# A change to a kernel

A Trainium2 kernel in raw Bass. Each change is traced through the code before it is run; then its result is given, and at the end why.

## The inputs

From the reference program:

~~~python
kernel_name = 'mk_decoder_preln_d1_seqx_r4_54d5a9'
~~~

The reference program's inputs, by name, type and shape:

~~~text
x: float32 [128, 128, 256]
ctx_1024: float32 [128, 128, 256]
L0_attn_Wq: float32 [256, 64]
L0_attn_bq: float32 [64]
L0_attn_Wk: float32 [256, 64]
L0_attn_bk: float32 [64]
L0_attn_Wv: float32 [256, 64]
L0_attn_bv: float32 [64]
L0_attn_Wg: float32 [256, 64]
L0_attn_bg: float32 [64]
L0_attn_Wo: float32 [64, 256]
L0_attn_bo: float32 [256]
L0_xattn_Wq: float32 [256, 256]
L0_xattn_bq: float32 [256]
L0_xattn_Wk: float32 [256, 256]
L0_xattn_bk: float32 [256]
L0_xattn_Wv: float32 [256, 256]
L0_xattn_bv: float32 [256]
L0_xattn_Wo: float32 [256, 256]
L0_xattn_bo: float32 [256]
L0_ffn_attention_mask: float32 [4, 1, 1024, 1024]
L0_ffn_position_ids: int32 [4, 1024]
L0_ffn_router_w: float32 [256, 1]
L0_ffn_router_b: float32 [1]
L0_ffn_wq: float32 [256, 256]
L0_ffn_wk: float32 [256, 256]
L0_ffn_wv: float32 [256, 256]
L0_ffn_wo: float32 [256, 256]
L0_ffn_w1: float32 [256, 1024]
L0_ffn_w2: float32 [1024, 256]
L0_ffn_ln1: float32 [256]
L0_ffn_ln2: float32 [256]
~~~

## The kernel

This version passes the check below. Parts that the changes do not touch are left out, as marked.

~~~python
from contextlib import ExitStack
import numpy as np
import concourse.bass as bass
from concourse import mybir
F32 = mybir.dt.float32
BF16 = mybir.dt.bfloat16
I32 = mybir.dt.int32
U32 = mybir.dt.uint32
ALU = mybir.AluOpType
ACT = mybir.ActivationFunctionType
AX = mybir.AxisListType
P = 128
D = 256
DC = D // P
KV = 64
LN_EPS = 1e-5
def need(eng, sem, value):
    if isinstance(value, int) and value <= 0:
        return
    eng.wait_ge(sem, value)
# ... lines 21 to 24 left out
        for parity in range(2):
# ... lines 26 to 28 left out
def run_skewed(eng, units, lead, tail, body, drain=1):
# ... lines 30 to 35 left out
        for parity in range(2):
# ... lines 37 to 41 left out
class Chain:
    def __init__(self, eng, sem, base, value=0):
        self.eng, self.sem, self.base, self.n = eng, sem, base, value
    def step(self, instruction):
        instruction.then_inc(self.sem, 1)
        self.n += 1
        return self.n
# ... lines 49 to 52 left out
def gla_phase(nc, units, hbm, x_all, ident, load_after):
    with ExitStack() as ctx:
        sb = lambda name, shape, dt=F32: ctx.enter_context(nc.sbuf_tensor(name, shape, dt))
        ps = lambda name, shape, dt=F32: ctx.enter_context(nc.psum_tensor(name, shape, dt))
        sem = lambda name: ctx.enter_context(nc.semaphore(name))
        w_qkg = sb("g_w_qkg", [P, 3, DC, KV])
        w_v = sb("g_w_v", [P, DC, KV])
        w_o = sb("g_w_o", [KV + 1, D])
        b_qkg = sb("g_b_qkg", [P, 3])
        nb_kg = sb("g_nb_kg", [P, 2])
        b_v = sb("g_b_v", [P, 2, KV])
        mask_far = sb("g_mask_far", [P, P])
        mask_near = sb("g_mask_near", [P, 5, P], I32)
        mhalf = sb("g_mhalf", [P, 2])
# ... lines 67 to 76 left out
        XW = 4 * P + 6 * 2 * P
        X = sb("g_X", [P, 2, XW])
# ... lines 79 to 138 left out
        block = ctx.enter_context(nc.Block())
        @block.sync
        def _(sp):
            x_src = hbm["x"].rearrange("b t d -> t b d")
            def body(u, parity, last):
                need(sp, x_dma[parity], (u - parity) * 8)
                sp.dma_start(x_all[:, bass.ds(u * 2, 2), :], x_src[:, bass.ds(u * 2, 2), :]).then_inc(x_dma[parity], 16)
                if isinstance(u, int) and u == 0:
                    load_consts(sp)
            run_units(sp, units, 0, body)
            load_after(sp)
        LEAD, TAIL = 4, 4
        @block.gpsimd
        def _(eng):
# ... lines 153 to 156 left out
            def rstd_of(u, parity):
# ... lines 158 to 188 left out
        def _(eng):
            def norm_of(u, parity):
                need(eng, hT_ps, u - 1)
                eng.wait_ge(rstd_done, u + 1)
                for r in range(2):
                    last = eng.activation(hn[:, parity, r, :], x_all[:, u * 2 + r, :], ACT.Identity,
                                          bias=shift[:, parity, r:r + 1], scale=rstd[:, parity, r:r + 1])
                last.then_inc(hn_done, 1)
# ... lines 197 to 213 left out
            def body(i, parity, on):
                if on(3):
                    norm_of(i + 3, 1 - parity)
                if isinstance(i, int) and i == -2:
                    eng.wait_ge(w_dma, NW)
                    eng.activation(nb_kg[:], b_qkg[:, 1:3], ACT.Copy, scale=-1.0).then_inc(setup_a, 1)
# ... lines 220 to 228 left out
        def _(eng):
# ... lines 230 to 234 left out
            def v_of(u, parity):
                eng.wait_ge(q_done, u + 1)
                need(eng, O_ps, u - 1)
                eng.tensor_tensor(v[:, parity], psP[:, 3 * P:4 * P].rearrange("p (b n) -> p b n", b=2), b_v[:], ALU.add).then_inc(v_done, 1)
            def gates_of(u, parity):
# ... lines 240 to 242 left out
                eng.reciprocal(X[:, parity, P:3 * P], ekg[:, parity, :]).then_inc(gates_done, 1)
            def gated_query_of(u, parity):
                eng.wait_ge(gates_done, u + 1)
                eng.wait_ge(q_done, u + 1)
                eng.tensor_tensor(X[:, parity, 0:P], X[:, parity, 3 * P:4 * P], X[:, parity, 2 * P:3 * P], ALU.mult).then_inc(qg_done, 1)
            def level_of(u, parity, k):
# ... lines 249 to 260 left out
                eng.tensor_tensor(o, a, f, ALU.mult).then_inc(level_done if k < 5 else X_done, 1)
            def stats_of(u, parity, load_parity):
                eng.wait_ge(x_dma[load_parity], (u - load_parity) * 8 + 16)
                need(eng, stats_done, u)
                settle(eng, dve_tally)
                for r in range(2):
                    last = eng.bn_stats(stats[:, r, :], x_all[:, u * 2 + r, :])
                last.then_inc(bn_done, 1)
            def mean_of(u, parity):
                eng.wait_ge(bn_done, u + 1)
                need(eng, hn_done, u - 1)
                settle(eng, dve_tally)
                for r in range(2):
                    last = eng.bn_aggr(mv[:, parity, r, :], stats[:, r, :])
                last.then_inc(stats_done, 1)
            def mask_of(u, parity, k):
                out = A[:, parity]
                if k == 0:
                    eng.wait_ge(L_ps, u + 1)
                    need(eng, O_ps, u - 1)
                    eng.tensor_tensor(out, psL[:, :, 0, 0:P], mask_far[:].unsqueeze(1).broadcast_to([P, 2, P]), ALU.mult).then_inc(mask_step, 1)
# ... lines 282 to 285 left out
                eng.copy_predicated(out, mask_near[:, k - 1, :].unsqueeze(1).broadcast_to([P, 2, P]), tile).then_inc(mask_step if k < 5 else A_done, 1)
            def residual_of(u):
                eng.wait_ge(W_ps, u + 1)
                eng.tensor_tensor(x_all[:, bass.ds(u * 2, 2), :], psW[:].rearrange("p (b d) -> p b d", b=2),
                                  x_all[:, bass.ds(u * 2, 2), :], ALU.add).then_inc(x1_done, 1)
            def body(i, parity, on):
                other = 1 - parity
# ... lines 293 to 312 left out
        def _(eng):
# ... lines 314 to 338 left out
            def levels(u, parity):
# ... lines 340 to 342 left out
                def pair(r, query, key, s, t, out):
                    rows = slice(r * KV, (r + 1) * KV)
# ... lines 345 to 366 left out
            def project_out(u, parity):
                eng.wait_ge(oT_done, u + 1)
                need(eng, x1_done, u)
                for r in range(2):
                    last = eng.matmul(psW[:, r * D:(r + 1) * D], oT[:, parity, r, :], w_o[:], start=True, stop=True)
                last.then_inc(W_ps, 1)
# ... lines 373 to 385 left out
            run_skewed(eng, units, LEAD, TAIL, body)
HEADS = 16
HD = D // HEADS
VW = HD + 1
def xattn_weights(nc, ctx, hbm):
    W = {name: ctx.enter_context(nc.sbuf_tensor("a_" + name, shape, F32)) for name, shape in (
        ("w_q", [P, DC, D]), ("w_k", [P, DC, D]), ("w_v", [P, DC, D]), ("w_o", [P, DC, D]),
# ... lines 393 to 405 stand in the diff
    return W, load
def xattn_phase(nc, units, hbm, W, x_all, ident, ln3_mean, ln3_rstd, ln3_dot, loads_after):
    with ExitStack() as ctx:
# ... lines 409 to 416 stand in the diff
        ctx_in = sb("a_ctx", [P, 2, 2, D])
        stats = sb("a_stats", [P, 2, 6])
# ... lines 419 to 424 left out
        qz = sb("a_qz", [P, 2, 2, DC, 2, P])
        kT = sb("a_kT", [P, 2, DC, 2, P])
# ... lines 427 to 433 stand in the diff
        oT = sb("a_oT", [P, 2, DC, P])
        stats3 = sb("a_stats3", [P, 2, 6])
        mv3 = sb("a_mv3", [P, 2, 2])
        vare3 = sb("a_vare3", [P, 2])
        prod = sb("a_prod", [P, 2, D])
# ... lines 439 to 446 stand in the diff
        pool_tally = sem("a_pool_tally")
        setup_v = sem("a_setup_v")
# ... lines 449 to 468 left out
        k_ps = sem("a_k_ps")
        v_ps = sem("a_v_ps")
# ... lines 471 to 479 stand in the diff
        oT_done = sem("a_oT_done")
        wo_ps = sem("a_wo_ps")
# ... lines 482 to 484 left out
        block = ctx.enter_context(nc.Block())
        @block.sync
        def _(sp):
            c_src = hbm["ctx_1024"].rearrange("b t d -> t b d")
            def body(u, parity, last):
                need(sp, cT_ps, u - 1)
                sp.dma_start(ctx_in[:, parity], c_src[:, bass.ds(u * 2, 2), :]).then_inc(ctx_dma[parity], 16)
# ... lines 492 to 498 stand in the diff
            def rstd_of(u):
                eng.wait_ge(stats_done, u + 1)
                need(eng, hn_done, u)
                settle(eng, pool_tally)
# ... lines 503 to 516 stand in the diff
                eng.tensor_tensor(rows, rows, b_o[:].unsqueeze(1).broadcast_to([P, 2, D]), ALU.add).then_inc(bo_done, 1)
            def join(u, r):
                eng.wait_ge(parts_done, u * 2 + r + 1)
                eng.tensor_tensor(parts[:, 0], parts[:, 0], parts[:, 1], ALU.add).then_inc(joined, 1)
            def rstd3_of(u):
# ... lines 522 to 524 left out
                eng.tensor_scalar(vare3[:], mv3[:, :, 1], 1.0, LN_EPS, ALU.mult, ALU.add).then_inc(vare3_done, 1)
                eng.wait_ge(vare3_done, u + 1)
                eng.tensor_tensor(ln3_rstd[:, bass.ds(u * 2, 2)], vare3[:], mhalf[:], ALU.pow).then_inc(rstd3_done, 1)
            def route(u):
                eng.wait_ge(x2_done, 2 * u + 2)
                need(eng, dot_done, u)
# ... lines 531 to 549 stand in the diff
            eng.wait_ge(setup_v, 1)
            def rows_turned(u):
                eng.wait_ge(hT_ps, u + 1)
                need(eng, q_ps, u)
                eng.activation(hT[:], psA[:].rearrange("p (c b t) -> p c b t", c=DC, b=2), ACT.Copy).then_inc(hT_done, 1)
            def context_turned(u):
                eng.wait_ge(cT_ps, u + 1)
                need(eng, v_ps, u)
# ... lines 558 to 565 stand in the diff
                                              ACT.Identity, bias=qb_cols[:, odd, ch:ch + 1], scale=odd_scale[:, odd:odd + 1])
# ... lines 567 to 582 stand in the diff
                need(eng, oT_done, row * 2)
                for odd in range(2):
                    for what in range(2):
                        half = odd ^ what
# ... lines 587 to 607 stand in the diff
            eng.wait_ge(w_dma, NW)
# ... lines 609 to 614 stand in the diff
                need(eng, stats_done, u)
                for r in range(2):
                    last = eng.bn_stats(stats[:, r, :], x_all[:, u * 2 + r, :])
                last.then_inc(bn_done, 1)
            def mean_of(u):
                eng.wait_ge(bn_done, u + 1)
                need(eng, hn_done, u)
                settle(eng, dve_tally)
                for r in range(2):
                    last = eng.bn_aggr(mv[:, r, :], stats[:, r, :])
                last.then_inc(stats_done, 1)
            def norm_of(u):
                eng.wait_ge(stats_done, u + 1)
                need(eng, hT_ps, u)
                eng.wait_ge(rstd_done, u + 1)
                for r in range(2):
                    last = eng.tensor_scalar(hn[:, r, :], x_all[:, u * 2 + r, :], mv[:, r, 0:1],
# ... lines 632 to 641 stand in the diff
                for r in range(2):
                    for odd in range(2):
                        heads = v1[:, parity, r].rearrange("p (n k) m -> p n k m", k=2)[:, :, odd, odd * HD:(odd + 1) * HD]
                        own = lambda t: t.rearrange("p (n k i) -> p n k i", k=2, i=HD)[:, :, odd, :]
                        last = eng.tensor_tensor(heads, own(psB[:, r * D:(r + 1) * D]), own(b_v[:]), ALU.add)
                last.then_inc(v_done, 1)
            def normalise(u, r, ch):
# ... lines 649 to 657 left out
                eng.tensor_tensor(oT[:, r, ch, :], parts[:, 0, 0, ch * P:(ch + 1) * P], rden[:, ch, :], ALU.mult).then_inc(oT_done, 1)
            def residual(u, r):
                eng.wait_ge(wo_ps, u * 2 + r + 1)
                eng.wait_ge(bo_done, u + 1)
                row = x_all[:, u * 2 + r, :]
                eng.tensor_tensor(row, psC[:, r * D:(r + 1) * D], row, ALU.add).then_inc(x2_done, 1)
            def stats3_of(u):
                eng.wait_ge(x2_done, u * 2 + 2)
                need(eng, mean3_done, u)
                settle(eng, dve_tally)
                for r in range(2):
                    last = eng.bn_stats(stats3[:, r, :], x_all[:, u * 2 + r, :])
                last.then_inc(bn3_done, 1)
            def mean3_of(u):
                eng.wait_ge(bn3_done, u + 1)
                need(eng, kept_done, u)
                need(eng, vare3_done, u)
                settle(eng, dve_tally)
                for r in range(2):
                    last = eng.bn_aggr(mv3[:, r, :], stats3[:, r, :])
                last.then_inc(mean3_done, 1)
            def keep_of(u):
                eng.wait_ge(mean3_done, u + 1)
                eng.tensor_copy(ln3_mean[:, bass.ds(u * 2, 2)], mv3[:, :, 0]).then_inc(kept_done, 1)
            def dot_of(u):
# ... lines 683 to 719 stand in the diff
            eng.wait_ge(w_dma, NW)
            eng.wait_ge(setup_v, 1)
            def turn_rows(u):
                eng.wait_ge(hn_done, u + 1)
                need(eng, q_done, u)
                for ch in range(DC):
                    for r in range(2):
                        last = eng.transpose(psA[:, (ch * 2 + r) * P:(ch * 2 + r + 1) * P], hn[:, r, ch * P:(ch + 1) * P], ident[:])
                last.then_inc(hT_ps, 1)
            def turn_context(u, parity):
                eng.wait_ge(ctx_dma[parity], (u - parity) * 8 + 16)
                need(eng, v_done, u)
                for ch in range(DC):
                    for r in range(2):
                        last = eng.transpose(psB[:, (ch * 2 + r) * P:(ch * 2 + r + 1) * P], ctx_in[:, parity, r, ch * P:(ch + 1) * P], ident[:])
                last.then_inc(cT_ps, 1)
# ... lines 736 to 741 left out
            def queries(u):
                eng.wait_ge(hT_done, u + 1)
                eng.wait_ge(k_done, u + 1)
                features(psA, w_q, hT).then_inc(q_ps, 1)
            def keys(u):
                eng.wait_ge(cT_done, u + 1)
                eng.wait_ge(hT_done, u + 1)
                features(psA, w_k, cT).then_inc(k_ps, 1)
            def values(u, r):
                eng.wait_ge(cT_done, u + 1)
                for ch in range(DC):
                    last = eng.matmul(psB[:, r * D:(r + 1) * D], cT[:, ch, r, :], w_v[:, ch, :], start=ch == 0, stop=ch == DC - 1)
# ... lines 754 to 783 stand in the diff
                    for q in range(4):
                        last = eng.matmul(psO[32 * q:32 * q + 32, (2 * odd + ch) * P:(2 * odd + ch + 1) * P],
                                          v1[:, parity, r, 8 * ch + 2 * q + odd, :], pT[:, r, q, 2 * ch + odd, :],
                                          start=True, stop=True, tile_position=(0, 32 * q))
                if ch == 1:
                    last.then_inc(pv_ps, 1)
            def project_out(u, r):
                eng.wait_ge(oT_done, (u * 2 + r) * 2 + 2)
                need(eng, x2_done, u * 2 + r)
# ... lines 793 to 825 stand in the diff
FF = 1024
FC = FF // P
# ... lines 828 to 832 left out
def route_weights(nc, ctx, hbm, tiles):
    W = {name: ctx.enter_context(nc.sbuf_tensor("r_" + name, shape, dt)) for name, shape, dt in (
        ("router", [P, D], F32), ("router_b", [P, 1], F32), ("iota_p", [P, 1], F32), ("own_slot", [P, 2], F32),
        ("pos_i", [P, 4], I32), ("pos_own", [P, tiles, 4], F32), ("inv_freq", [P, HD // 2], F32))}
    W["dma"] = ctx.enter_context(nc.semaphore("r_w_dma"))
    W["count"] = 7 * 16
    def load(sp):
        for n, name in (("iota_p", "iota_p"), ("own_slot", "own_slot"), ("pos_i", "positions"), ("pos_own", "pos_own"), ("inv_freq", "inv_freq")):
            sp.dma_start(W[n][:], hbm[name]).then_inc(W["dma"], 16)
        for n, name in (("router", "router"), ("router_b", "L0_ffn_router_b")):
            sp.dma_start(W[n][:], hbm[name].partition_broadcast(P)).then_inc(W["dma"], 16)
    return W, load
def route_phase(nc, hbm, rows, W, out, ln3_mean, ln3_dot, ident, scratch_idx):
    tiles = rows // ROWS_PER_TILE
    with ExitStack() as ctx:
        sb = lambda name, shape, dt=F32: ctx.enter_context(nc.sbuf_tensor(name, shape, dt))
        ps = lambda name, shape, dt=F32: ctx.enter_context(nc.psum_tensor(name, shape, dt))
        sem = lambda name: ctx.enter_context(nc.semaphore(name))
        router, router_b, iota_p, own_slot, pos_i, pos_own, inv_freq = (
            W[n] for n in ("router", "router_b", "iota_p", "own_slot", "pos_i", "pos_own", "inv_freq"))
        w_dma, NW = W["dma"], W["count"]
# ... lines 854 to 879 left out
        sel_done = sem("r_sel_done")
        pos_ps = sem("r_pos_ps")
        ang_done = sem("r_ang_done")
        block = ctx.enter_context(nc.Block())
        scratch_w = nc.dram_tensor("scratch_w", [rows * SLOTS], F32).ap()
        @block.sync
        def _(sp):
            sp.wait_ge(top_done, 1)
            sp.dma_start(scratch_idx.rearrange("(b r) -> b r", r=SLOTS), idx_f[:]).then_inc(scratch_out, 16)
            sp.dma_start(scratch_w.rearrange("(b r) -> b r", r=SLOTS), top[:]).then_inc(scratch_out, 16)
            sp.wait_ge(scratch_out, 32)
            sp.dma_start(idx_b[:], scratch_idx.partition_broadcast(P)).then_inc(scratch_in, 16)
            with nc.allow_non_contiguous_dma(reason="a slot on each partition"):
                sp.dma_start(idx_c[:], scratch_idx.rearrange("(i p) -> p i", p=P)).then_inc(scratch_in, 16)
                sp.dma_start(out["w_sel"][:], scratch_w.rearrange("(i p) -> p i", p=P)).then_inc(scratch_in, 16)
        @block.tensor
        def _(eng):
            eng.wait_ge(w_done, 1)
            eng.transpose(psW[:, 0:P], w_all[:], ident[:]).then_inc(wt_ps, 1)
            eng.wait_ge(top_done, 2)
            eng.transpose(psK[:, 0:P], keep[:], ident[:]).then_inc(keep_ps, 1)
# ... lines 901 to 905 left out
        def _(eng):
            eng.wait_ge(ang_done, 1)
            eng.activation(out["sin_cos"][:], ang[:], ACT.Sin)
        @block.vector
        def _(eng):
# ... lines 911 to 917 left out
            eng.tensor_scalar(w_all[:], w_all[:], router_b[:, 0:1], None, ALU.add).then_inc(w_done, 1)
# ... lines 919 to 953 left out
def ffn_weights(nc, ctx, hbm):
    W = {name: ctx.enter_context(nc.sbuf_tensor("f_" + name, shape, F32)) for name, shape in (
# ... lines 956 to 959 left out
    W["dma"] = ctx.enter_context(nc.semaphore("f_w_dma"))
    W["count"] = 5 * 16
    def load(sp):
        for n, name in (("outside", "outside"), ("odd_scale", "odd_scale"), ("own_rows", "own_rows"),
                        ("iota_p", "iota_p"), ("mhalf", "mhalf")):
            sp.dma_start(W[n][:], hbm[name]).then_inc(W["dma"], 16)
    return W, load
def ffn_phase(nc, hbm, rows, W, r_in, x_all, ident, scratch_idx, x_out):
    tiles = rows // ROWS_PER_TILE
    with ExitStack() as ctx:
        sb = lambda name, shape, dt=F32: ctx.enter_context(nc.sbuf_tensor(name, shape, dt))
        sem = lambda name: ctx.enter_context(nc.semaphore(name))
        W2 = 2
        w_q = sb("f_w_q", [P, DC, D])
        w_k = sb("f_w_k", [P, DC, D])
        w_v = sb("f_w_v", [P, DC, D])
        w_o = sb("f_w_o", [P, DC, D])
# ... lines 977 to 984 left out
        outside, odd_scale, own_rows, iota_p, mhalf = (
# ... lines 986 to 1001 left out
        qz = sb("f_qz", [P, W2, 2, DC, P])
        kT = sb("f_kT", [P, W2, DC, P])
# ... lines 1004 to 1009 left out
        ps = ctx.enter_context(nc.psum_tensor("f_ps", [P, W2, 4, 512], F32))
# ... lines 1011 to 1021 left out
        block = ctx.enter_context(nc.Block())
# ... lines 1023 to 1036 left out
        def _(sp):
            def slots_of(i):
                for w in range(W2):
                    used(sp, "sel_v", i, w)
                    sp.dma_start(idx_b[:, w, :], scratch_idx[bass.ds((i * W2 + w) * P, P)].partition_broadcast(P)).then_inc(idx_dma[w], 16)
# ... lines 1042 to 1050 left out
            sp.dma_start(mask[:], hbm["ffn_mask"]).then_inc(mask_dma, 16)
            for k in range(2):
                sp.dma_start(ln[:, k, :], hbm[f"L0_ffn_ln{k + 1}"].partition_broadcast(P)).then_inc(ln_dma, 16)
            sp.dma_start(iota_f[:], hbm["iota_f"]).then_inc(ln_dma, 16)
            for dst, name in ((w_q, "L0_ffn_wq"), (w_k, "L0_ffn_wk"), (w_v, "L0_ffn_wv"), (w_o, "ffn_wo_by_head"), (w_1, "L0_ffn_w1"), (w_2, "L0_ffn_w2")):
                sp.dma_start(dst[:], hbm[name].rearrange("(c p) n -> p c n", p=P)).then_inc(late_dma, 16)
# ... lines 1057 to 1060 left out
        def _(eng):
# ... lines 1062 to 1079 left out
        def _(eng):
# ... lines 1081 to 1096 left out
            def rows_turned(i):
                copy("hT_a", "hT_ps", i, lambda w: flat(hT, w), lambda w: bank(w, 2, 0, D))
# ... lines 1099 to 1127 left out
        def _(eng):
# ... lines 1129 to 1169 left out
            def body(i, last):
# ... lines 1171 to 1220 left out
                for w in range(W2):
                    done(eng, "wo_ps", i, w)
                    eng.tensor_tensor(flat(kT, w), bank(w, 2, 0, D), xs[:, w, :], ALU.add).then_inc(S["x1_v"], 1)
                for w in range(W2):
                    done(eng, "x1_v", i, w)
                    eng.tensor_tensor_reduce(hn[:, w, :], flat(kT, w), flat(kT, w), 1.0, 0.0, ALU.mult, ALU.add, ss[:, w, 1:2]).then_inc(S["ss2_v"], 1)
                for w in range(W2):
                    done(eng, "ss2_v", i, w)
                    done(eng, "rs2_p", i, w)
                    eng.scalar_tensor_tensor(hn[:, w, :], flat(kT, w), rs[:, w, 1:2], ln[:, 1, :], ALU.mult, ALU.mult).then_inc(S["hn2_v"], 1)
# ... lines 1231 to 1233 left out
                for w in range(W2):
                    done(eng, "w2_ps", i, w)
                    used(eng, "scat_b_ps", i, w)
                    eng.tensor_tensor(xo[:, w, :], bank(w, 2, 0, D), flat(kT, w), ALU.add).then_inc(S["xo_v"], 1)
                    done(eng, "xo_v", i, w)
                    eng.tensor_scalar(xo[:, w, :], xo[:, w, :], r_in["w_sel"][:, bass.ds(tile(i, w), 1)], None, ALU.mult).then_inc(S["proc_v"], 1)
                for half, (ready, finished) in enumerate((("scat_a_ps", "end_a_v"), ("scat_b_ps", "end_v"))):
                    for w in range(W2):
# ... lines 1242 to 1245 left out
                        eng.tensor_tensor(x_rows, ps[:, w, 0:2].rearrange("p b n -> p (b n)"), x_rows, ALU.add).then_inc(S[finished], 1)
# ... lines 1247 to 1252 left out
        def _(eng):
# ... lines 1254 to 1279 left out
            def turn_rows(i):
                for w in range(W2):
                    done(eng, "hn_v", i, w)
                    used(eng, "xo_v", i, w)
                    turned(bank(w, 2, 0, D), hn[:, w, :]).then_inc(S["hT_ps"], 1)
            def body(i, last):
# ... lines 1286 to 1298 left out
                for w in range(W2):
# ... lines 1300 to 1303 left out
                    for q in range(4):
                        rows_q = slice(32 * q, 32 * q + 32)
                        for k in range(4):
                            ch, odd = k // 2, k % 2
# ... lines 1308 to 1314 left out
                for w in range(W2):
                    done(eng, "pt_v", i, w)
                    settle(eng, pe_tally)
                    for at in range(HEADS):
                        q, ch, odd = at // 4, at % 4 // 2, at % 2
# ... lines 1320 to 1324 left out
                    ins.then_inc(S["pv_ps"], 1)
                for w in range(W2):
                    done(eng, "o_v", i, w)
                    turned(bank(w, 1, 0, D), qz[:, w, 0].rearrange("p c s -> p (c s)")).then_inc(S["oT_ps"], 1)
# ... lines 1329 to 1373 left out
def program(nc, hbm, x_out):
    rows = hbm["x"].shape[0]
    tiles = rows // ROWS_PER_TILE
    with ExitStack() as ctx:
        sb = lambda name, shape: ctx.enter_context(nc.sbuf_tensor(name, shape, F32))
        x_all = sb("x_all", [P, rows, D])
        ident = sb("ident", [P, P])
        norm = sb("norm3", [P, rows, 2])
        routed = {
# ... lines 1383 to 1387 left out
        scratch_idx = nc.dram_tensor("scratch_idx", [rows * SLOTS], F32).ap()
        f_weights, load_f = ffn_weights(nc, ctx, hbm)
        with ExitStack() as until_routed:
            ln3_mean = until_routed.enter_context(nc.sbuf_tensor("ln3_mean", [P, rows], F32))
            ln3_dot = until_routed.enter_context(nc.sbuf_tensor("ln3_dot", [P, rows], F32))
            r_weights, load_r = route_weights(nc, until_routed, hbm, tiles)
            with ExitStack() as until_attended:
                a_weights, load_a = xattn_weights(nc, until_attended, hbm)
                gla_phase(nc, rows // 2, hbm, x_all, ident, load_a)
                xattn_phase(nc, rows // 2, hbm, a_weights, x_all, ident, ln3_mean, norm[:, :, 0], ln3_dot, (load_r, load_f))
            route_phase(nc, hbm, rows, r_weights, routed, ln3_mean, ln3_dot, ident, scratch_idx)
        ffn_phase(nc, hbm, rows, f_weights, routed, x_all, ident, scratch_idx, x_out)
def shape_constants(rows):
    i = np.arange(P)
    split = np.zeros((P, P), np.int64)
    for k in range(7):
        split[((i[:, None] ^ i[None, :]) >> k) > 0] = 1 << k
    before = i[:, None] < i[None, :]
    near = [(split == h) & before for h in (8, 4, 2, 1)] + [split == 0]
    own = i[:, None] // SLOTS % 2 == np.arange(2)[None, :]
    pos_own = np.zeros((P, rows // ROWS_PER_TILE, 4), np.float32)
    pos_own[:, 1:, 3] = 1.0
    pos_own[i, 0, np.minimum(i // SLOTS, 3)] = 1.0
    k = np.arange(32)
    same = (k[None, :] // SLOTS == (i[:, None] // SLOTS) % 2) & (k[None, :] % SLOTS != SLOTS - 1)
    freq = (1.0 / np.float32(10000.0) ** (np.arange(0, HD, 2, dtype=np.float32) / np.float32(HD))).astype(np.float32)
    odd = (i // HD) % 2
    return {
        "ident": np.eye(P, dtype=np.float32),
        "mask_far": ((split >= 16) & before).astype(np.float32),
# ... lines 1418 to 1423 stand in the diff
        "own_rows": (i[:, None] // SLOTS == np.arange(ROWS_PER_TILE)[None, :]).astype(np.float32),
        "own_slot": own.astype(np.float32),
        "pos_own": pos_own,
        "outside": np.where(same, 0.0, -1e30).astype(np.float32),
        "inv_freq": np.ascontiguousarray(np.broadcast_to(freq[None, :], (P, HD // 2))),
    }
def laid_out(inputs):
    a = {k: np.asarray(v) for k, v in inputs.items()}
    rows = a["x"].shape[0]
# ... lines 1433 to 1444 left out
def kernel(**inputs):
# ... lines 1446 to 1449 left out
    hbm = {k: nc.dram_tensor(f"in_{k}", a.shape, mybir.dt.from_np(a.dtype), kind="ExternalInput").ap() for k, a in arrays.items()}
# ... lines 1451 to 1454 left out
~~~

## The check

Each version is built for the chip and then run in the instruction-level simulator with its race detector on. The run must end, and the outputs must be finite and agree with the reference within bounds. A version can fail by a data race, a semaphore race, a deadlock, NaN or inf, wrong values, a read of memory that it has not written, or a refusal by the build. The simulator fills memory that was never written with NaN and refuses most reads of bytes that still belong to an earlier tile. The race detector takes semaphore waits and drains, with what follows from them, as order. Queue order serves between TensorE's matmuls and transposes, except in the row-tile case below; on another engine it does not order a compute instruction's write after an earlier compute instruction's read, whatever the distance. It also counts as data races, when nothing orders them, two engines on one PSUM bank and 32-partition quadrant, reads included; two matmuls from different row tiles of one tiling mode into one bank and quadrant; and two Pool instructions in which different Q7 cores both read or both write the same 16 partitions, the cores being counted from each operand's start partition. A wait on an engine's compute instruction covers its earlier compute instructions. Most reads of SBUF or PSUM bytes last written under another tensor's name are refused, padding included.

## Change 1, to the kernel above

~~~diff
--- before.py
+++ after.py
@@ -393,13 +393,13 @@
         ("b_cols", [P, 2, DC]),
         ("odd_scale", [P, 2]),
         ("half_rows", [P, 2]),
-        ("mhalf", [P, 2]), ("b_v", [P, D]), ("b_o", [P, D]), ("router", [P, D]))}
+        ("mhalf", [P, 2]), ("b_v", [P, D]), ("b_o", [P, D]), ("router", [P, D]), ("head_sel", [P, 4]))}
     W["dma"] = ctx.enter_context(nc.semaphore("a_w_dma"))
-    W["count"] = 11 * 16
+    W["count"] = 12 * 16
     def load(sp):
         for n, name in (("w_q", "Wq"), ("w_k", "Wk"), ("w_v", "Wv"), ("w_o", "Wo")):
             sp.dma_start(W[n][:], hbm["L0_xattn_" + name].rearrange("(c p) n -> p c n", p=P)).then_inc(W["dma"], 16)
-        for n, name in (("b_cols", "xattn_bias_cols"), ("odd_scale", "odd_scale"), ("half_rows", "half_rows"), ("mhalf", "mhalf")):
+        for n, name in (("b_cols", "xattn_bias_cols"), ("odd_scale", "odd_scale"), ("half_rows", "half_rows"), ("mhalf", "mhalf"), ("head_sel", "head_sel")):
             sp.dma_start(W[n][:], hbm[name]).then_inc(W["dma"], 16)
         for n, name in (("b_v", "L0_xattn_bv"), ("b_o", "L0_xattn_bo"), ("router", "router")):
             sp.dma_start(W[n][:], hbm[name].partition_broadcast(P)).then_inc(W["dma"], 16)
@@ -409,8 +409,8 @@
         sb = lambda name, shape, dt=F32: ctx.enter_context(nc.sbuf_tensor(name, shape, dt))
         ps = lambda name, shape, dt=F32: ctx.enter_context(nc.psum_tensor(name, shape, dt))
         sem = lambda name: ctx.enter_context(nc.semaphore(name))
-        w_q, w_k, w_v, w_o, b_cols, odd_scale, half_rows, mhalf, b_v, b_o, router = (
-            W[n] for n in ("w_q", "w_k", "w_v", "w_o", "b_cols", "odd_scale", "half_rows", "mhalf", "b_v", "b_o", "router"))
+        w_q, w_k, w_v, w_o, b_cols, odd_scale, half_rows, mhalf, b_v, b_o, router, head_sel = (
+            W[n] for n in ("w_q", "w_k", "w_v", "w_o", "b_cols", "odd_scale", "half_rows", "mhalf", "b_v", "b_o", "router", "head_sel"))
         w_dma, NW = W["dma"], W["count"]
         qb_cols = sb("a_qb_cols", [P, 2, DC])
         ident_bf = sb("a_ident_bf", [P, P], BF16)
@@ -427,7 +427,9 @@
         qz_bf = sb("a_qz_bf", [P, 2, 2, DC, 2, P], BF16)
         k_bf = sb("a_k_bf", [P, 2, DC, 2, P], BF16)
         v1 = sb("a_v1", [P, 2, 2, HEADS, 2 * HD])
-        nmax = sb("a_nmax", [P, 2, 4], BF16)
+        nmax = sb("a_nmax", [P, P], BF16)
+        nmaxT = sb("a_nmaxT", [P, P], BF16)
+        head_row = sb("a_head_row", [P, 4], BF16)
         pT = sb("a_pT", [P, 2, 4, 4, P])
         parts = sb("a_parts", [P, 2, 2, 2 * P])
         rden = sb("a_rden", [P, 2, P])
@@ -439,8 +441,8 @@
         psA = ps("a_psA", [P, 512])
         psB = ps("a_psB", [P, 512])
         psC = ps("a_psC", [P, 512])
-        psM = [ps(f"a_psM{i}", [P, 512]) for i in range(2)]
-        psE = [ps(f"a_psE{i}", [P, 512]) for i in range(2)]
+        psM = ps("a_psM", [P, 2, 512])
+        psE = ps("a_psE", [P, 2, 512])
         psO = ps("a_psO", [P, 512])
         ctx_dma = [sem("a_ctx_even"), sem("a_ctx_odd")]
         dve_tally = sem("a_dve_tally")
@@ -471,9 +473,12 @@
         q_done = sem("a_q_done")
         k_done = sem("a_k_done")
         v_done = sem("a_v_done")
-        qk_bf_done = sem("a_qk_bf_done")
+        k_bf_done = sem("a_k_bf_done")
+        q_bf_done = sem("a_q_bf_done")
         max_ps = sem("a_max_ps")
         nmax_done = sem("a_nmax_done")
+        nmaxT_ps = sem("a_nmaxT_ps")
+        nmaxT_done = sem("a_nmaxT_done")
         score_ps = sem("a_score_ps")
         p_done = sem("a_p_done")
         pv_ps = sem("a_pv_ps")
@@ -492,7 +497,7 @@
             run_units(sp, units, 0, body)
             for load in loads_after:
                 load(sp)
-        LEAD, TAIL, DRAIN = 2, 2, 2
+        LEAD, TAIL, DRAIN = 3, 3, 2
         @block.gpsimd
         def _(eng):
             eng.wait_ge(w_dma, NW)
@@ -503,14 +508,16 @@
                 eng.tensor_scalar(vare[:], mv[:, :, 1], 1.0, LN_EPS, ALU.mult, ALU.add).then_inc(vare_done, 1)
                 eng.wait_ge(vare_done, u + 1)
                 eng.tensor_tensor(rstd[:], vare[:], mhalf[:], ALU.pow).then_inc(rstd_done, 1)
-            def narrow(u, parity):
-                need(eng, max_ps, 8 * (u - 1))
+            def narrow_keys(u, parity):
+                need(eng, max_ps, 4 * (u - 1))
                 eng.wait_ge(k_done, u + 1)
                 settle(eng, pool_tally)
-                eng.tensor_scalar(k_bf[:, parity], kT[:, parity], 1.0, 0.0, ALU.mult, ALU.add)
+                eng.tensor_scalar(k_bf[:, parity], kT[:, parity], 1.0, 0.0, ALU.mult, ALU.add).then_inc(k_bf_done, 1)
+            def narrow_queries(u, parity):
+                need(eng, max_ps, 4 * (u - 1))
                 eng.wait_ge(q_done, u + 1)
                 settle(eng, pool_tally)
-                eng.tensor_scalar(qz_bf[:, parity], qz[:, parity], 1.0, 0.0, ALU.mult, ALU.add).then_inc(qk_bf_done, 1)
+                eng.tensor_scalar(qz_bf[:, parity], qz[:, parity], 1.0, 0.0, ALU.mult, ALU.add).then_inc(q_bf_done, 1)
             def bias_out(u):
                 eng.wait_ge(hn_done, u + 1)
                 rows = x_all[:, bass.ds(u * 2, 2), :]
@@ -531,19 +538,21 @@
                 eng.tensor_tensor(prod[:], x_all[:, bass.ds(u * 2, 2), :],
                                   router[:].unsqueeze(1).broadcast_to([P, 2, D]), ALU.mult).then_inc(prod_done, 1)
             def body(i, parity, on):
-                if on(-2):
-                    route(i - 2)
+                if on(1):
+                    narrow_keys(i + 1, 1 - parity)
                 if on(-1):
                     join(i - 1, 1)
                 if on(1):
-                    narrow(i + 1, 1 - parity)
-                    bias_out(i + 1)
+                    narrow_queries(i + 1, 1 - parity)
+                if on(2):
+                    bias_out(i + 2)
                 if on(0):
                     join(i, 0)
-                if on(2):
-                    rstd_of(i + 2)
+                if on(3):
+                    rstd_of(i + 3)
                 if on(-2):
                     rstd3_of(i - 2)
+                    route(i - 2)
             run_skewed(eng, units, LEAD, TAIL, body, DRAIN)
         @block.scalar
         def _(eng):
@@ -558,8 +567,8 @@
                 eng.activation(cT[:], psB[:].rearrange("p (c b t) -> p c b t", c=DC, b=2), ACT.Copy).then_inc(cT_done, 1)
             def queries(u, parity):
                 eng.wait_ge(q_ps, u + 1)
-                need(eng, score_ps, 8 * (u - 1))
-                need(eng, qk_bf_done, u - 1)
+                need(eng, score_ps, 4 * (u - 1))
+                need(eng, q_bf_done, u - 1)
                 for odd in range(2):
                     for ch in range(DC):
                         last = eng.activation(qz[:, parity, odd, ch], psA[:, ch * 2 * P:(ch + 1) * 2 * P].rearrange("p (b t) -> p b t", b=2),
@@ -567,16 +576,22 @@
                 last.then_inc(q_done, 1)
             def keys(u, parity):
                 eng.wait_ge(k_ps, u + 1)
-                need(eng, score_ps, 8 * (u - 1))
-                need(eng, qk_bf_done, u - 1)
+                need(eng, score_ps, 4 * (u - 1))
+                need(eng, k_bf_done, u - 1)
                 for ch in range(DC):
                     last = eng.activation(kT[:, parity, ch], psA[:, ch * 2 * P:(ch + 1) * 2 * P].rearrange("p (b t) -> p b t", b=2),
                                           ACT.Identity, bias=b_cols[:, 1, ch:ch + 1])
                 last.then_inc(k_done, 1)
+            def maxima_turned(u, j):
+                pair = slice(64 * (j % 2), 64 * (j % 2) + 64)
+                eng.wait_ge(nmaxT_ps, u * 4 + j + 1)
+                need(eng, score_ps, u * 4 + j - 1)
+                eng.activation(nmaxT[pair, :], psM[pair, 0, 0:P], ACT.Copy).then_inc(nmaxT_done, 1)
             def weights(u, j):
-                eng.wait_ge(score_ps, u * 8 + j + 1)
-                need(eng, pv_ps, (u - 1) * 2 + j // 4 + 1)
-                eng.activation(pT[:, j // 4, j % 4], psE[j % 2][:].rearrange("p (k t) -> p k t", k=4), ACT.Exp).then_inc(p_done, 1)
+                r, pair = j // 2, j % 2
+                eng.wait_ge(score_ps, u * 4 + j + 1)
+                need(eng, pv_ps, (u - 1) * 2 + r + 1)
+                eng.activation(pT[:, r, 2 * pair:2 * pair + 2], psE[:].rearrange("p q (k t) -> p q k t", k=4), ACT.Exp).then_inc(p_done, 1)
             def parts_of(u, r):
                 row = u * 2 + r
                 eng.wait_ge(pv_ps, row + 1)
@@ -587,21 +602,29 @@
                         last = eng.activation(parts[:, odd, what], psO[:, odd * 2 * P:(odd + 1) * 2 * P], ACT.Copy, scale=half_rows[:, half:half + 1])
                 last.then_inc(parts_done, 1)
             def body(i, parity, on):
-                for j in range(8):
-                    if on(0):
-                        weights(i, j)
-                    if j == 0 and on(1):
-                        context_turned(i + 1)
-                    if j == 1 and on(1):
-                        rows_turned(i + 1)
-                    if j == 1 and on(-1):
-                        parts_of(i - 1, 1)
-                    if j == 5 and on(0):
-                        parts_of(i, 0)
-                    if j == 2 and on(1):
-                        keys(i + 1, 1 - parity)
-                    if j == 4 and on(1):
-                        queries(i + 1, 1 - parity)
+                other = 1 - parity
+                if on(1):
+                    context_turned(i + 1)
+                    rows_turned(i + 1)
+                if on(0):
+                    maxima_turned(i, 0)
+                    weights(i, 0)
+                if on(-1):
+                    parts_of(i - 1, 1)
+                if on(0):
+                    maxima_turned(i, 1)
+                if on(1):
+                    keys(i + 1, other)
+                if on(0):
+                    weights(i, 1)
+                if on(1):
+                    queries(i + 1, other)
+                if on(0):
+                    maxima_turned(i, 2)
+                    weights(i, 2)
+                    parts_of(i, 0)
+                    maxima_turned(i, 3)
+                    weights(i, 3)
             run_skewed(eng, units, LEAD, TAIL, body, DRAIN)
         @block.vector
         def _(eng):
@@ -609,6 +632,8 @@
             for odd in range(2):
                 eng.tensor_scalar(qb_cols[:, odd, :], b_cols[:, 0, :], odd_scale[:, odd:odd + 1], None, ALU.mult)
             eng.tensor_copy(ident_bf[:], ident[:])
+            eng.tensor_copy(head_row[:], head_sel[:])
+            eng.memset(nmax[:], 0.0)
             eng.memset(v1[:], 1.0).then_inc(setup_v, 1)
             eng.wait_ge(setup_v, 1)
             def stats_of(u):
@@ -632,10 +657,11 @@
                                              rstd[:, r:r + 1], ALU.subtract, ALU.mult)
                 last.then_inc(hn_done, 1)
             def maxima(u, j):
-                eng.wait_ge(max_ps, u * 8 + j + 1)
-                need(eng, score_ps, u * 8 + j - 1)
-                eng.tensor_reduce(nmax[:, j % 2, :], psM[j % 2][:].rearrange("p (k s) -> p k s", k=4), AX.X, ALU.max,
-                                  negate=True).then_inc(nmax_done, 1)
+                eng.wait_ge(max_ps, u * 4 + j + 1)
+                need(eng, nmaxT_ps, u * 4 + j)
+                pair = 64 * (j % 2)
+                out = nmax[:, pair:pair + 64].rearrange("p (q c) -> p q c", c=32)[:, :, 0:4]
+                eng.tensor_reduce(out, psM[:].rearrange("p q (k s) -> p q k s", k=4), AX.X, ALU.max, negate=True).then_inc(nmax_done, 1)
             def values(u, parity):
                 eng.wait_ge(v_ps, u + 1)
                 need(eng, pv_ps, 2 * (u - 1))
@@ -683,37 +709,37 @@
                 eng.wait_ge(prod_done, u + 1)
                 eng.tensor_reduce(ln3_dot[:, bass.ds(u * 2, 2)], prod[:], AX.X, ALU.add).then_inc(dot_done, 1)
             def body(i, parity, on):
-                for j in range(8):
-                    if j < 7 and on(0):
-                        maxima(i, j + 1)
-                    if j == 7 and on(1):
-                        maxima(i + 1, 0)
-                    if j == 0:
-                        if on(1):
-                            norm_of(i + 1)
-                    if j in (0, 1) and on(-1):
-                        normalise(i - 1, 0, j)
-                    if j == 1 and on(-2):
-                        residual(i - 2, 1)
-                    if j == 2 and on(-2):
-                        stats3_of(i - 2)
-                    if j in (3, 4) and on(-1):
-                        normalise(i - 1, 1, j - 3)
-                    if j == 4 and on(-1):
-                        residual(i - 1, 0)
-                    if j == 5:
-                        if on(-2):
-                            mean3_of(i - 2)
-                        if on(2):
-                            stats_of(i + 2)
-                    if j == 6:
-                        if on(-2):
-                            keep_of(i - 2)
-                            dot_of(i - 2)
-                        if on(2):
-                            mean_of(i + 2)
-                    if j == 7 and on(1):
-                        values(i + 1, 1 - parity)
+                if on(0):
+                    maxima(i, 1)
+                if on(-1):
+                    normalise(i - 1, 0, 0)
+                    normalise(i - 1, 0, 1)
+                if on(0):
+                    maxima(i, 2)
+                if on(2):
+                    norm_of(i + 2)
+                if on(-2):
+                    residual(i - 2, 1)
+                    stats3_of(i - 2)
+                if on(0):
+                    maxima(i, 3)
+                if on(-1):
+                    normalise(i - 1, 1, 0)
+                    normalise(i - 1, 1, 1)
+                if on(1):
+                    values(i + 1, 1 - parity)
+                    maxima(i + 1, 0)
+                if on(-1):
+                    residual(i - 1, 0)
+                if on(-2):
+                    mean3_of(i - 2)
+                if on(3):
+                    stats_of(i + 3)
+                if on(-2):
+                    keep_of(i - 2)
+                    dot_of(i - 2)
+                if on(3):
+                    mean_of(i + 3)
             run_skewed(eng, units, LEAD, TAIL, body, DRAIN)
         @block.tensor
         def _(eng):
@@ -754,30 +780,38 @@
                 if r == 1:
                     last.then_inc(v_ps, 1)
             def rough_scores(u, parity, j):
-                r, q = j // 4, j % 4
-                rows = slice(32 * q, 32 * q + 32)
-                eng.wait_ge(qk_bf_done, u + 1)
-                need(eng, nmax_done, u * 8 + j - 1)
+                r, pair = j // 2, j % 2
+                eng.wait_ge(k_bf_done, u + 1)
+                eng.wait_ge(q_bf_done, u + 1)
+                need(eng, nmaxT_done, u * 4 + j)
                 for ch in range(DC):
                     for odd in range(2):
                         k = ch * 2 + odd
-                        last = eng.matmul(psM[j % 2][:, k * P:(k + 1) * P], qz_bf[rows, parity, odd, ch, r, :], k_bf[rows, parity, ch, r, :],
-                                          start=True, stop=True)
+                        for b in range(2):
+                            rows = slice(64 * pair + 32 * b, 64 * pair + 32 * b + 32)
+                            last = eng.matmul(psM[:, b, k * P:(k + 1) * P], qz_bf[rows, parity, odd, ch, r, :], k_bf[rows, parity, ch, r, :],
+                                              start=True, stop=True)
                 last.then_inc(max_ps, 1)
+            def turn_maxima(u, j):
+                eng.wait_ge(nmax_done, u * 4 + j + 1)
+                eng.matmul(psM[:, 0, 0:P], nmax[:], ident_bf[:], start=True, stop=True).then_inc(nmaxT_ps, 1)
             def scores(u, parity, j):
-                r, q = j // 4, j % 4
-                rows = slice(32 * q, 32 * q + 32)
-                need(eng, p_done, u * 8 + j - 1)
-                eng.wait_ge(nmax_done, u * 8 + j + 1)
+                r, pair = j // 2, j % 2
+                need(eng, p_done, u * 4 + j)
+                for ch in range(DC):
+                    for b in range(2):
+                        rows = slice(64 * pair + 32 * b, 64 * pair + 32 * b + 32)
+                        eng.matmul(psE[:, b, ch * 2 * P:(ch + 1) * 2 * P], kT[rows, parity, ch, r, :], qz[rows, parity, :, ch, r, :],
+                                   start=ch == 0, stop=False, skip_group_check=True)
+                eng.wait_ge(nmaxT_done, u * 4 + j + 1)
                 for k in range(4):
-                    eng.matmul(psE[j % 2][:, k * P:(k + 1) * P], nmax[:, j % 2, k:k + 1].broadcast_to([P, P]), ident_bf[:],
-                               start=k == 0, stop=False, skip_group_check=True)
-                for ch in range(DC):
-                    last = eng.matmul(psE[j % 2][:, ch * 2 * P:(ch + 1) * 2 * P], kT[rows, parity, ch, r, :], qz[rows, parity, :, ch, r, :],
-                                      start=False, stop=True, skip_group_check=True)
+                    for b in range(2):
+                        rows = slice(64 * pair + 32 * b, 64 * pair + 32 * b + 32)
+                        last = eng.matmul(psE[:, b, k * P:(k + 1) * P], head_row[rows, k:k + 1].broadcast_to([32, P]), nmaxT[rows, :],
+                                          start=False, stop=True, skip_group_check=True)
                 last.then_inc(score_ps, 1)
             def weigh(u, parity, r, ch):
-                eng.wait_ge(p_done, u * 8 + r * 4 + 4)
+                eng.wait_ge(p_done, u * 4 + r * 2 + 2)
                 eng.wait_ge(v_done, u + 1)
                 need(eng, parts_done, u * 2 + r)
                 for odd in range(2):
@@ -793,33 +827,40 @@
                 for ch in range(DC):
                     last = eng.matmul(psC[:, r * D:(r + 1) * D], oT[:, r, ch, :], w_o[:, ch, :], start=ch == 0, stop=ch == DC - 1)
                 last.then_inc(wo_ps, 1)
+            def step(i, parity, on, j):
+                if on(0):
+                    turn_maxima(i, j)
+                    scores(i, parity, j)
+                if j < 3 and on(0):
+                    rough_scores(i, parity, j + 1)
+                if j == 3 and on(1):
+                    rough_scores(i + 1, 1 - parity, 0)
             def body(i, parity, on):
                 other = 1 - parity
-                for j in range(8):
-                    if j < 7 and on(0):
-                        rough_scores(i, parity, j + 1)
-                    if j == 7 and on(1):
-                        rough_scores(i + 1, other, 0)
-                    if on(0):
-                        scores(i, parity, j)
-                    if j == 0 and on(1):
-                        turn_context(i + 1, other)
-                    if j == 1 and on(1):
-                        turn_rows(i + 1)
-                    if j in (0, 1) and on(-1):
-                        weigh(i - 1, other, 1, j)
-                    if j in (4, 5) and on(0):
-                        weigh(i, parity, 0, j - 4)
-                    if j == 2 and on(1):
-                        keys(i + 1)
-                    if j == 3 and on(-1):
-                        project_out(i - 1, 0)
-                    if j == 4 and on(1):
-                        queries(i + 1)
-                    if j in (5, 6) and on(1):
-                        values(i + 1, j - 5)
-                    if j == 7 and on(-1):
-                        project_out(i - 1, 1)
+                step(i, parity, on, 0)
+                if on(-1):
+                    weigh(i - 1, other, 1, 0)
+                    weigh(i - 1, other, 1, 1)
+                if on(1):
+                    keys(i + 1)
+                step(i, parity, on, 1)
+                if on(-1):
+                    project_out(i - 1, 0)
+                if on(1):
+                    queries(i + 1)
+                step(i, parity, on, 2)
+                if on(0):
+                    weigh(i, parity, 0, 0)
+                    weigh(i, parity, 0, 1)
+                if on(1):
+                    values(i + 1, 0)
+                    values(i + 1, 1)
+                step(i, parity, on, 3)
+                if on(2):
+                    turn_context(i + 2, parity)
+                    turn_rows(i + 2)
+                if on(-1):
+                    project_out(i - 1, 1)
             run_skewed(eng, units, LEAD, TAIL, body, DRAIN)
 SLOTS = 16
 ROWS_PER_TILE = P // SLOTS
@@ -1418,6 +1459,7 @@
         "mask_near": np.ascontiguousarray(np.stack(near, 1).astype(np.int32)),
         "odd_scale": np.stack([(odd == 0) * HD ** -0.5, (odd == 1) * HD ** -0.5], 1).astype(np.float32),
         "half_rows": np.stack([odd == 0, odd == 1], 1).astype(np.float32),
+        "head_sel": (i[:, None] % 32 == np.arange(4)[None, :]).astype(np.float32),
         "mhalf": np.full((P, 2), -0.5, np.float32),
         "iota_p": i[:, None].astype(np.float32),
         "iota_f": np.ascontiguousarray(np.broadcast_to(i[None, :], (P, P)).astype(np.float32)),
~~~

### Trace

1. Hunks in order.
 - Weights: `head_sel` [P,4] added, count 11 → 12.
 - Unpacking: one more name.
 - SBUF: `nmax` becomes [P,P] BF16; `nmaxT` and `head_row` are new.
 - PSUM: `psM` and `psE` become one two-bank tensor each.
 - Semaphores: `qk_bf_done` splits into `k_bf_done` and `q_bf_done`; `nmaxT_ps` and `nmaxT_done` are new.
 - LEAD and TAIL go 2 → 3.
 - Pool: `narrow` is split, and `route` moves from first to last in the body.
 - Scalar: `maxima_turned` added, `weights` takes two banks, body reordered.
 - Vector: setup of `head_row` and `nmax`, `maxima` over two banks, body reordered, statistics at distance 3.
 - Tensor: two row tiles per step, `turn_maxima`, new order.
 - Constants: `head_sel`.

2. Counts. The loads are 4 + 5 + 3 = 12, matching `12 * 16`. PSUM is psA, psB, psC, psO at one bank each plus two of two banks: 8 banks, as before. SBUF grows by a few hundred bytes per partition; the total cannot be formed from the printed lines.

3. Are the new operands written first? `head_row`, `nmax` (zeroed) and `v1` are set on Vector before `.then_inc(setup_v, 1)`. Tensor has `eng.wait_ge(setup_v, 1)`, which covers the earlier ones. `nmaxT` is written 64 partitions at a time, `nmaxT[pair, :]`, and the scores read only the two 32-row slices of that pair. No unwritten byte is read.

4. Values of the maximum path. `rough_scores` puts queries on partitions and keys on columns; the reduction gives [P,2,4] in columns 64·pair + 32·b + k. The matmul with `ident_bf` puts column c on partition c. `head_row[rows, k:k+1]` is one only at partition%32 == k, so the product is the negated maximum of head k, per query, on every key row. The algebra agrees with the old broadcast.

5. Accumulation in `psE`. Per bank, ch 0 has `start=True` and clears the bank's bits; ch 1 writes clear columns, thus overwrites; the four head matmuls then add. The Trainium skill's PSUM page states this bit behaviour. Each bank gets a single row tile per step (0 or 64 in bank 0, 32 or 96 in bank 1), and between steps `need(eng, p_done, u * 4 + j)` stands. No row-tile clash there.

6. `psM` bank 0 is written by rough, read by Vector, written by the turn, read by Scalar, then written by the next rough. The waits are `max_ps`, `nmax_done`, `nmaxT_ps`, and `nmaxT_done` at u*4+j. For u=0, j=1: rough waits `nmaxT_done` ≥ 1, the copy of j=0. `nmax` is rewritten only after `nmaxT_ps` ≥ u*4+j, and `nmaxT` only after `score_ps` ≥ u*4+j−1. The chain holds.

7. Does the Tensor/Scalar order cycle? Tensor at i: step 0, `weigh(i-1,1)`, `keys(i+1)`, step 1, `project_out(i-1,0)`, `queries(i+1)`, step 2, and so on. Scalar: both turned copies, turn 0, weights 0, `parts_of(i-1,1)`, turn 1, keys, weights 1, queries. Tensor `queries` needs `k_done`, and Scalar's `keys` stands before its `weights(i,1)`. `parts_of(i,0)` needs `oT_done` 4i from `normalise(i-1,1,*)`, which follows `maxima(i,3)`; that needs rough 3, issued after scores 2, which needs only Scalar's turn 2, earlier than `parts_of(i,0)`. These two queues proceed.

8. Pool's moved `route`. Does any Vector instruction that Pool waits on sit behind one that waits on `route`? Pool's new order at i ends: `join(i, 0)`, `rstd_of(i + 3)`, `rstd3_of(i - 2)`, `route(i - 2)`. Vector's new order ends: `stats_of(i + 3)`, `keep_of(i - 2)`, `dot_of(i - 2)`, `mean_of(i + 3)`.

9. The waits. `rstd_of(u)`: `eng.wait_ge(stats_done, u + 1)`. `stats_done` is incremented by `mean_of(u)`. `dot_of(u)`: `eng.wait_ge(prod_done, u + 1)`. `prod_done` is incremented in `route(u)`.

10. By hand at i=2, with at least 6 units. Vector: `mean_of(3)` ran at i=0 and `mean_of(4)` at i=1, so `stats_done` = 5. Pool reaches `rstd_of(5)` and waits for `stats_done` ≥ 6, which only `mean_of(5)` gives. Vector at i=2 reaches `dot_of(0)` and waits for `prod_done` ≥ 1. Only `route(0)` gives that, and Pool has it behind `rstd_of(5)`. Each stands in front of what the other needs.

11. Could an earlier `route(0)` or `mean_of(5)` exist? `on(-2)` with i=2 is the first body holding unit 0 in `route`; `on(3)` at i=2 is the only one holding unit 5. At i=0 and i=1 `on(-2)` is false, so those trips pass. The queues are in order (Vector strict FIFO; Pool waits on its own sequencer), so neither instruction can overtake. In the old order `route(i - 2)` stood first on Pool, ahead of `rstd_of(i + 2)`, so its product came without any mean.

12. Are there 6 units? The feed-forward phase takes `W2 = 2` tiles of `ROWS_PER_TILE` = 8 rows at once, so rows is at least 16 and units at least 8. At i=2, unit 5 exists.

13. Remaining places. `bias_out(i + 2)` waits `hn_done` i+3 from `norm_of(i + 2)`, whose `rstd_done` came one trip earlier: no cycle. `turn_context(i + 2)` needs `v_done` i+2 from `values(i + 1)` of the same trip, and that needs nothing later from Tensor. The body of `run_skewed` is left out, so how it handles the odd LEAD is not visible; the cycle in step 10 does not rest on it.

14. Weighing. The score path looks ordered and correct in value. The Pool/Vector cycle at i=2 is certain on every schedule: `rstd_of(5)` before `route(0)` on one side, `dot_of(0)` before `mean_of(5)` on the other. No race found comes before it. The forecast is a hang in the attention phase.

Verdict before the run: it deadlocks (chance of passing: 3 in 100).

### Result

The version deadlocked.

~~~text
DeadlockException: Deadlock detected!
simulate(): machine quiescent with 44 timeline(s) still parked — deadlock:
  core 0 I-1837: parked on SemWait { wait: SyncWait { sync_type: semaphore, id: 154, ant_name: Some("a_stats_done"), wait_mode: sem_ge_imm, wait_value: Some(6), wait_reg: None }, receive_overhead_ns: 8 }
  core 0 I-2300: parked on SemWait { wait: SyncWait { sync_type: semaphore, id: 177, ant_name: Some("a_oT_done"), wait_mode: sem_ge_imm, wait_value: Some(10), wait_reg: None }, receive_overhead_ns: 8 }
  core 0 I-2938: parked on SemWait { wait: SyncWait { sync_type: semaphore, id: 180, ant_name: Some("a_prod_done"), wait_mode: sem_ge_imm, wait_value: Some(1), wait_reg: None }, receive_overhead_ns: 7 }
  core 0 I-4435: parked on SemWait { wait: SyncWait { sync_type: semaphore, id: 171, ant_name: Some("a_nmax_done"), wait_mode: sem_ge_imm, wait_value: Some(14), wait_reg: None }, receive_overhead_ns: 29 }
[cut]
~~~

## Trying a fix

Steps 9 and 10 of the trace already found this. `a_stats_done` at 6 is Pool in `rstd_of(5)`, and `a_prod_done` at 1 is Vector in `dot_of(0)`. The `a_nmax_done` wait for 14, `turn_maxima(3, 1)`, and the `a_oT_done` wait for 10 follow from it. The printed message is cut.

~~~diff
--- before.py
+++ after.py
@@ -549,9 +549,10 @@
                 if on(0):
                     join(i, 0)
+                if on(-2):
+                    route(i - 2)
                 if on(3):
                     rstd_of(i + 3)
                 if on(-2):
                     rstd3_of(i - 2)
-                    route(i - 2)
             run_skewed(eng, units, LEAD, TAIL, body, DRAIN)
         @block.scalar
~~~

`route(i - 2)` needs `x2_done` from `residual(i - 2, 1)`, which Vector issues before `dot_of(i - 2)`. Its product then frees `dot_of` and `mean_of(i + 3)`, which feeds `rstd_of(i + 3)`. The joins before `route` need only earlier Vector work. No count or space changes. The remaining risk is a race, or a fault in the left-out loop code with the odd LEAD, that the hang hid; a pass is the likelier result. Chance of passing: 77 in 100.

The patched version stopped with an error in the simulator.

~~~text
RuntimeError: Attempt to update semaphore #136 f_idx_dma1 but uncleared and last updated by g_W_ps
~~~

### A second try, on top of the first

The first patch removed the printed deadlock; the run now stops at another fault, which the hang hid. Semaphore 136 is updated as `f_idx_dma1` although `g_W_ps` updated it last and nothing cleared it. The first message gives cross-attention ids 154 to 180, above 136, so a phase likely takes unused ids first, and the last phase wraps onto `gla_phase`'s. Change 1 set this off: it replaces `qk_bf_done` by two and adds `nmaxT_ps` and `nmaxT_done`, a net three. A repair can return those three. Pool's query narrowing covers its earlier key narrowing. Tensor alternates rough scores and turns, so `max_ps` can count both, at 2g+1 and 2g+2 for g = 4u+j. Scalar alternates turned copies and weights, so `p_done` can do likewise.

~~~diff
--- before.py
+++ after.py
@@ -474,10 +474,7 @@
         k_done = sem("a_k_done")
         v_done = sem("a_v_done")
-        k_bf_done = sem("a_k_bf_done")
         q_bf_done = sem("a_q_bf_done")
         max_ps = sem("a_max_ps")
         nmax_done = sem("a_nmax_done")
-        nmaxT_ps = sem("a_nmaxT_ps")
-        nmaxT_done = sem("a_nmaxT_done")
         score_ps = sem("a_score_ps")
         p_done = sem("a_p_done")
@@ -510,10 +507,10 @@
                 eng.tensor_tensor(rstd[:], vare[:], mhalf[:], ALU.pow).then_inc(rstd_done, 1)
             def narrow_keys(u, parity):
-                need(eng, max_ps, 4 * (u - 1))
+                need(eng, max_ps, 8 * (u - 1))
                 eng.wait_ge(k_done, u + 1)
                 settle(eng, pool_tally)
-                eng.tensor_scalar(k_bf[:, parity], kT[:, parity], 1.0, 0.0, ALU.mult, ALU.add).then_inc(k_bf_done, 1)
+                eng.tensor_scalar(k_bf[:, parity], kT[:, parity], 1.0, 0.0, ALU.mult, ALU.add)
             def narrow_queries(u, parity):
-                need(eng, max_ps, 4 * (u - 1))
+                need(eng, max_ps, 8 * (u - 1))
                 eng.wait_ge(q_done, u + 1)
                 settle(eng, pool_tally)
@@ -579,5 +576,5 @@
                 eng.wait_ge(k_ps, u + 1)
                 need(eng, score_ps, 4 * (u - 1))
-                need(eng, k_bf_done, u - 1)
+                need(eng, q_bf_done, u - 1)
                 for ch in range(DC):
                     last = eng.activation(kT[:, parity, ch], psA[:, ch * 2 * P:(ch + 1) * 2 * P].rearrange("p (b t) -> p b t", b=2),
@@ -586,7 +583,7 @@
             def maxima_turned(u, j):
                 pair = slice(64 * (j % 2), 64 * (j % 2) + 64)
-                eng.wait_ge(nmaxT_ps, u * 4 + j + 1)
+                eng.wait_ge(max_ps, u * 8 + 2 * j + 2)
                 need(eng, score_ps, u * 4 + j - 1)
-                eng.activation(nmaxT[pair, :], psM[pair, 0, 0:P], ACT.Copy).then_inc(nmaxT_done, 1)
+                eng.activation(nmaxT[pair, :], psM[pair, 0, 0:P], ACT.Copy).then_inc(p_done, 1)
             def weights(u, j):
                 r, pair = j // 2, j % 2
@@ -659,6 +656,5 @@
                 last.then_inc(hn_done, 1)
             def maxima(u, j):
-                eng.wait_ge(max_ps, u * 4 + j + 1)
-                need(eng, nmaxT_ps, u * 4 + j)
+                eng.wait_ge(max_ps, u * 8 + 2 * j + 1)
                 pair = 64 * (j % 2)
                 out = nmax[:, pair:pair + 64].rearrange("p (q c) -> p q c", c=32)[:, :, 0:4]
@@ -783,7 +779,6 @@
             def rough_scores(u, parity, j):
                 r, pair = j // 2, j % 2
-                eng.wait_ge(k_bf_done, u + 1)
                 eng.wait_ge(q_bf_done, u + 1)
-                need(eng, nmaxT_done, u * 4 + j)
+                need(eng, p_done, u * 8 + 2 * j - 1)
                 for ch in range(DC):
                     for odd in range(2):
@@ -796,8 +791,8 @@
             def turn_maxima(u, j):
                 eng.wait_ge(nmax_done, u * 4 + j + 1)
-                eng.matmul(psM[:, 0, 0:P], nmax[:], ident_bf[:], start=True, stop=True).then_inc(nmaxT_ps, 1)
+                eng.matmul(psM[:, 0, 0:P], nmax[:], ident_bf[:], start=True, stop=True).then_inc(max_ps, 1)
             def scores(u, parity, j):
                 r, pair = j // 2, j % 2
-                need(eng, p_done, u * 4 + j)
+                need(eng, p_done, u * 8 + 2 * j)
                 for ch in range(DC):
                     for b in range(2):
@@ -805,5 +800,5 @@
                         eng.matmul(psE[:, b, ch * 2 * P:(ch + 1) * 2 * P], kT[rows, parity, ch, r, :], qz[rows, parity, :, ch, r, :],
                                    start=ch == 0, stop=False, skip_group_check=True)
-                eng.wait_ge(nmaxT_done, u * 4 + j + 1)
+                eng.wait_ge(p_done, u * 8 + 2 * j + 1)
                 for k in range(4):
                     for b in range(2):
@@ -813,5 +808,5 @@
                 last.then_inc(score_ps, 1)
             def weigh(u, parity, r, ch):
-                eng.wait_ge(p_done, u * 4 + r * 2 + 2)
+                eng.wait_ge(p_done, u * 8 + r * 4 + 4)
                 eng.wait_ge(v_done, u + 1)
                 need(eng, parts_done, u * 2 + r)
~~~

The phase declares as many semaphores as before change 1, so later phases should get the ids that the passing kernel had. Each merged count has one engine in strict alternation, prologue included, and every printed wait on it is rescaled, so order and values stay. The risks are a left-out wait on a merged count and wrong values or races that the stop hid. The arithmetic is simple, so a pass is likely. Chance of passing: 82 in 100.

The patched version passed the check.

The run confirms the new order in Pool's body and the three returned semaphores together; it tested neither merged count alone, and the patched version was not run on a chip. Neither fault appears any more. The cycle is broken; the reuse is avoided by the number of semaphores alone, since no printed line was added that clears a released one. The separate signal for narrowed keys is given up. "need only earlier Vector work" is false: `join` waits for Scalar's `parts_done`. "order and values stay" is too strong: Scalar's `keys` now waits for the query narrowing, and `8 * (u - 1)` also for a turn. Which ids a phase takes was inferred.

## Why change 1 failed

Each queue meets its waits in program order. Before change 1 `route(i - 2)` stood first in the Pool body, so the product came before that trip's wait for a new mean. Change 1 put it behind `rstd_of(i + 3)`, while Vector has `dot_of(i - 2)` in front of `mean_of(i + 3)`. A chip would be harmed too (not run); the Trainium skill's page on debugging hangs lists unsatisfiable semaphore waits as a cause.

The second run showed a second fault. A semaphore given back by one phase keeps its count, and the simulator refuses an update to it under another name until it is cleared. No printed line clears the semaphores of `gla_phase`. What protected the last phase was, by inference from the two runs, the number of semaphores declared before it: with three fewer in `xattn_phase`, the run met no such reuse. The patched version is back at that number.

The trace in hindsight. Step 10 decided the first fault, and the first message bears it out.

The word "only" in step 7 is too strong: `scores(i, 2)` also waits through `p_done` for `weights(i, 1)`, but Scalar issues that before turn 2, so the order argued there stands.

Step 12 inferred "units at least 8" from `W2` and `ROWS_PER_TILE`, with the feed-forward loop left out; the wait for 6 confirms that unit 5 exists. Step 13 named `run_skewed` as unseen, and the passing run shows that its left-out lines cope with the odd LEAD.

Step 1 listed the semaphores that change 1 adds, but step 2 counted loads, PSUM and SBUF and not semaphores. That is where the second fault could have been suspected. The values of steps 4 and 5 were not tested by the run that hung; the patched version keeps the operands of that score path, changes some of its waits and counts, and passes.

To carry over. When a software-pipelined change moves a block within one engine's body or lengthens a lead, write the waits of each pair of queues in order for the first trip where all distances are active. Check that the two queues do not each wait in front of what the other needs; a wait for a later unit ahead of work for an older one is harmless where the other queue can serve it without that work. Count the added semaphores over all phases too: where released ones are not cleared, a few more in one phase can make a later phase reuse an id that still holds a count.
